# A change to a kernel

A Trainium2 kernel in Tile. Each change is traced through the code before it is run; then its result is given, and at the end why.

## The inputs

The reference program's inputs, by name, type and shape:

~~~text
x: float32 [512, 512]
src: int32 [16896]
dst: int32 [16896]
edge_type_2: int32 [16896]
L0_gnn_Wq: float32 [512, 512]
L0_gnn_bq: float32 [512]
L0_gnn_Wk: float32 [512, 512]
L0_gnn_bk: float32 [512]
L0_gnn_Wv: float32 [512, 512]
L0_gnn_bv: float32 [512]
L0_gnn_Wo: float32 [512, 512]
L0_gnn_bo: float32 [512]
L0_gnn_W1: float32 [512, 1024]
L0_gnn_b1: float32 [1024]
L0_gnn_W2: float32 [1024, 512]
L0_gnn_b2: float32 [512]
L0_gnn_g1: float32 [512]
L0_gnn_be1: float32 [512]
L0_gnn_g2: float32 [512]
L0_gnn_be2: float32 [512]
L1_gnn_lin_W: float32 [512, 512]
L1_gnn_lin_b: float32 [512]
L1_gnn_lin_a: float32 [512]
L1_gnn_conv_W1: float32 [2, 512, 512]
L1_gnn_conv_b1: float32 [2, 512]
L1_gnn_conv_a: float32 [2]
L1_gnn_conv_W2: float32 [2, 512, 512]
L1_gnn_conv_b2: float32 [2, 512]
L1_gnn_bn_gamma: float32 [2, 512]
L1_gnn_bn_beta: float32 [2, 512]
L2_gnn_W: float32 [512, 512]
L2_gnn_b: float32 [512]
L3_gnn_basis1: float32 [30, 512, 512]
L3_gnn_att1: float32 [2, 30]
L3_gnn_gate_w1: float32 [2, 512, 1]
L3_gnn_root1: float32 [512, 512]
L3_gnn_bias1: float32 [512]
L3_gnn_basis2: float32 [30, 512, 512]
L3_gnn_att2: float32 [2, 30]
L3_gnn_gate_w2: float32 [2, 512, 1]
L3_gnn_root2: float32 [512, 512]
L3_gnn_bias2: float32 [512]
~~~

## The kernel

This version passes the check below.

~~~python
from contextlib import ExitStack
import concourse.bass as bass
import concourse.tile as tile
from concourse import mybir
from concourse.masks import make_identity
from concourse._compat import with_exitstack
F32 = mybir.dt.float32
F16 = mybir.dt.float16
BF16 = mybir.dt.bfloat16
I32 = mybir.dt.int32
F32R = mybir.dt.float32r
AF = mybir.ActivationFunctionType
ALU = mybir.AluOpType
AX = mybir.AxisListType
P = 128
N = 512
D = 512
T = N // P
E = 16896
NCH = E // P
H = 8
HD = D // H
NB = 30
KB = NB * T
RB = 4
G = 16
FEW = 4095
LESS = 2.0 ** -12
MARGIN = 2
SIGNED = (14, 24, 24, 24)
BEHIND = 6
AHEAD = 4
EPS = 1e-5
SLOPE = 0.01
FAR = -1e30
HALF = 1984 * LESS
ROUND = 1.5 * 2.0 ** 23
BQ, BK, B1, CB1, CB2, GAM, BET, GW1, GW2, NCOL = 0, 4, 8, 16, 24, 32, 40, 48, 56, 64
CA, AT1, AT2, NSC = 0, 2, 62, 122
ROWS = ["bv", "bo", "g1", "be1", "b2", "g2", "be2", "lin_b", "lin_a", "l2_b", "bias1", "bias2"]
class Stream:
    def __init__(self, loads, ahead):
        self.loads, self.tiles, self.at, self.ahead = loads, [], 0, ahead
        self.start(ahead)
    def start(self, upto):
        while len(self.tiles) < min(upto, len(self.loads)):
            self.tiles.append(self.loads[len(self.tiles)]())
    def take(self):
        self.at += 1
        self.start(self.at + self.ahead - 1)
        return self.tiles[self.at - 1]
@with_exitstack
def gnn_kernel(ctx: ExitStack, tc: tile.TileContext, out: bass.AP, a: dict):
    nc = tc.nc
    const = ctx.enter_context(tc.tile_pool(name="const", bufs=1))
    small = ctx.enter_context(tc.tile_pool(name="small", bufs=2))
    work = ctx.enter_context(tc.tile_pool(name="work", bufs=1))
    wpool = ctx.enter_context(tc.tile_pool(name="w", bufs=3))
    rpool = ctx.enter_context(tc.tile_pool(name="rows", bufs=5))
    spool = ctx.enter_context(tc.tile_pool(name="sums", bufs=2))
    bpool = ctx.enter_context(tc.tile_pool(name="basis", bufs=AHEAD))
    pbas = ctx.enter_context(tc.tile_pool(name="pbas", bufs=1, space=bass.MemoryType.PSUM))
    edges = ExitStack()
    psum = [edges.enter_context(tc.tile_pool(name="psum", bufs=1, space=bass.MemoryType.PSUM))]
    turn = [["ao", "ao", "ps"], 0]
    def bank(tag):
        return psum[-1].tile([P, 512], F32, tag=tag, name=tag, bufs={"cnt": 2, "ao": 2, "ps": 1, "acc": 4, "pr": 2, "pg": 1}[tag])
    def ps():
        turn[1] += 1
        return bank(turn[0][turn[1] % len(turn[0])])
    def big(tag):
        return work.tile([P, T, 512], F32, tag=tag, name="big" + tag)
    def nat(ap):
        return ap.rearrange("(k p) f -> p k f", p=P)
    ep = edges.enter_context(tc.tile_pool(name="edges", bufs=1))
    op = edges.enter_context(tc.tile_pool(name="onehot", bufs=BEHIND + 1))
    raw = ExitStack()
    rp = raw.enter_context(tc.tile_pool(name="raw", bufs=1))
    idx = rp.tile([P, 3, P], I32, name="idx")
    idx2 = rp.tile([NCH - P, 3, P], I32, name="idx2")
    for i, name in enumerate(("dst", "src", "edge_type_2")):
        nc.sync.dma_start(idx[:, i, :], a[name][0:P * P].rearrange("(c p) -> c p", p=P))
        nc.sync.dma_start(idx2[:, i, :], a[name][P * P:E].rearrange("(c p) -> c p", p=P))
    x = const.tile([P, T, D], F32, name="x")
    for t in range(T):
        nc.scalar.dma_start(x[:, t, :], a["x"][t * P:(t + 1) * P, :])
    ident = const.tile([P, P], F32, name="ident")
    make_identity(nc, ident)
    share = NCH // T
    span = [(max(0, share * t - MARGIN), min(NCH, share * t + share + MARGIN)) for t in range(T)]
    tiles_of = [[t for t in range(T) if span[t][0] <= c < span[t][1]] for c in range(NCH)]
    lim = rp.tile([P, 2, NCH], F32, name="lim")
    for c0 in range(NCH):
        if c0 and tiles_of[c0] == tiles_of[c0 - 1]:
            continue
        c1 = next((c for c in range(c0, NCH) if tiles_of[c] != tiles_of[c0]), NCH)
        nc.gpsimd.memset(lim[:, 0, c0:c1], float(P * tiles_of[c0][0]))
        nc.gpsimd.memset(lim[:, 1, c0:c1], float(P * tiles_of[c0][-1] + P))
    cols = const.tile([P, NCOL], F32, name="cols")
    nc.gpsimd.dma_start(cols, a["cols"])
    scal = const.tile([P, NSC], F32, name="scal")
    nc.gpsimd.dma_start(scal, a["scal"].to_broadcast([P, NSC]))
    it = rp.tile([P, N], I32, name="it")
    nc.gpsimd.iota(it, pattern=[[1, N]], base=0, channel_multiplier=0)
    Bc = [const.tile([P, T, N], F32, name=f"Bc{r}") for r in range(2)]
    zero = ep.tile([P, 512], F16, name="zero")
    nc.gpsimd.memset(zero, 0.0)
    apart = const.tile([P, T, N], BF16, name="apart")
    nc.gpsimd.memset(apart, 1.0)
    def w_load(ap, queue=nc.gpsimd):
        def load():
            t = wpool.tile([P, T, 512], F32, tag="w", name="w")
            queue.dma_start(t, nat(ap))
            return t
        return load
    weights = Stream(
        [w_load(a[n], nc.sync) for n in ("Wq", "Wk", "Wv")] + [w_load(a["Wo"])]
        + [w_load(a["W1"][:, 512 * i:512 * i + 512]) for i in range(2)]
        + [w_load(a["W2"][512 * i:512 * i + 512, :]) for i in range(2)]
        + [w_load(a["lin_WT"])]
        + [w_load(a[n][l]) for l in range(2) for n in ("conv_W1T", "conv_W2T")]
        + [w_load(a[n]) for n in ("l2_W", "root1", "root2")],
        2,
    )
    def row_load(i):
        def load():
            t = rpool.tile([P, 512], F32, tag="row", name="row")
            nc.gpsimd.dma_start(t, a["rows"][i:i + 1, :].to_broadcast([P, 512]))
            return t
        return load
    rows = Stream([row_load(i) for i in range(len(ROWS))], 4)
    def basis_load(l, n, g):
        def load():
            t = bpool.tile([KB, RB, 512], F32, tag="basis", name="basis")
            of = a[f"basis{l + 1}"].rearrange("b (q n j g) o -> (b q) n j g o", q=T, j=4, g=RB)
            nc.sync.dma_start(t, of[:, n, :, g, :])
            return t
        return load
    bases = Stream([basis_load(l, n, g) for l in range(2) for n in range(P // G) for g in range(RB)], 0)
    bases.ahead = AHEAD
    dram = ctx.enter_context(tc.tile_pool(name="dram", bufs=1, space=bass.MemoryType.DRAM))
    summed = [dram.tile([P // G, P, 512], F32, name=f"summed{l}") for l in range(2)]
    wide = [const.tile([P, 64], F32, name=f"wide{l}") for l in range(2)]
    sums = []
    def basis_step(n=1):
        for _ in range(n):
            if bases.at == 2 * P // RB:
                return
            l, at = divmod(bases.at, P // RB)
            t = bases.take()
            n, g = divmod(at, RB)
            if g == 0:
                sums[:] = [pbas.tile([P, 512], F32, tag="bas", name="bas")]
            for j in range(4):
                tc.keep_in_program_order(nc.tensor.matmul(
                    sums[0][32 * j:32 * j + 32, :], lhsT=wide[l][:KB, 24 - 8 * g:56 - 8 * g],
                    rhs=t[:, j, :], start=(g == 0), stop=(g == RB - 1)))
            if g == RB - 1:
                o = spool.tile([P, 512], F32, tag="sums", name="sums")
                nc.scalar.copy(o, sums[0])
                nc.scalar.dma_start(summed[l][n], o)
    def wrel_load(l, r):
        def load():
            t = late.tile([P, T, 512], F32, tag="wrel", name="wrel", bufs=2)
            of = summed[l].rearrange("n (x m) o -> (n x) m o", m=2 * T)
            nc.gpsimd.dma_start(t, of[:, T * r:T * r + T, :])
            return t
        return load
    eps = const.tile([P, 1], F32, name="eps")
    nc.vector.memset(eps, EPS)
    ones = const.tile([P, 1], F32, name="ones")
    nc.vector.memset(ones, 1.0)
    def select():
        vi = rp.tile([P, NB], I32, name="vi")
        nc.gpsimd.iota(vi, pattern=[[-T, NB]], base=0, channel_multiplier=1)
        qi = rp.tile([P, T], I32, name="qi")
        nc.gpsimd.iota(qi, pattern=[[1, T]], base=0, channel_multiplier=0)
        v = rp.tile([P, NB], F32, name="v")
        nc.vector.tensor_copy(v, vi)
        q4 = rp.tile([P, T], F32, name="q4")
        nc.vector.tensor_copy(q4, qi)
        low = rp.tile([P, NB], F32, name="low")
        nc.vector.tensor_scalar(low, v, 0.0, None, op0=ALU.is_ge)
        sel = rp.tile([P, NB], F32, name="sel")
        nc.vector.scalar_tensor_tensor(sel, v, float(T - 1), low, op0=ALU.is_le, op1=ALU.mult)
        pick = rp.tile([P, 5, NB], F32, name="pick")
        nc.vector.tensor_mul(pick[:, 0, :], v, sel)
        att = scal[:, AT1:AT1 + 4 * NB].rearrange("p (x b) -> p x b", b=NB)
        nc.vector.tensor_mul(pick[:, 1:5, :], att, sel[:, None, :].to_broadcast([P, 4, NB]))
        got = rp.tile([P, 5], F32, name="got")
        nc.vector.tensor_reduce(got, pick, AX.X, ALU.add)
        isq = rp.tile([P, T], F32, name="isq")
        nc.vector.tensor_scalar(isq, q4, got[:, 0:1], None, op0=ALU.is_equal)
        for l in range(2):
            nc.gpsimd.memset(wide[l], 0.0)
            for r in range(2):
                at = 1 + 2 * l + r
                nc.vector.tensor_scalar(wide[l][:, 24 + T * r:24 + T * r + T], isq, got[:, at:at + 1], None,
                                        op0=ALU.mult)
    def product(p, pairs):
        for i, (lhsT, rhs) in enumerate(pairs):
            nc.tensor.matmul(p, lhsT=lhsT, rhs=rhs, start=(i == 0), stop=(i == len(pairs) - 1))
    def ts(i):
        return slice(i * P, (i + 1) * P)
    def on(ins):
        return tc.keep_in_program_order(ins)
    def flip(src, s, dst=None):
        p = ps()
        for k in range(T):
            nc.tensor.transpose(p[:, ts(k)], src[:, s, ts(k)], ident)
        p = p.rearrange("q (k n) -> q k n", k=T)
        if dst is None:
            return p
        nc.scalar.copy(dst[:, :, ts(s)], p)
    def stat(name, n=1):
        return small.tile([P, n], F32, name=name, bufs=3)
    def stats(v):
        st = stat("st", 6)
        nc.vector.bn_stats(st, v)
        mv = stat("mv", 2)
        nc.vector.bn_aggr(mv, st)
        sd = stat("sd")
        nc.scalar.activation(sd, mv[:, 1:2], AF.Sqrt, bias=eps)
        rstd = stat("rstd")
        nc.vector.reciprocal(rstd, sd)
        return mv[:, 0:1], rstd
    def norm_relu(to, v):
        mean, rstd = stats(v)
        nm = stat("nm")
        nc.vector.tensor_scalar(nm, mean, rstd, -1.0, op0=ALU.mult, op1=ALU.mult)
        nc.scalar.activation(to, v, AF.Relu, bias=nm, scale=rstd)
    def norm_affine(v, g, b):
        mean, rstd = stats(v)
        nc.vector.scalar_tensor_tensor(v, v, mean, g, op0=ALU.subtract, op1=ALU.mult)
        nc.vector.scalar_tensor_tensor(v, v, rstd, b, op0=ALU.mult, op1=ALU.add)
    far_off = const.tile([P, P], BF16, name="far_off")
    nc.vector.tensor_scalar(far_off, ident, FAR, None, op0=ALU.mult)
    deg = const.tile([P, T], F32, name="deg")
    iot = ep.tile([P, N], F16, name="iot")
    nc.vector.tensor_copy(iot, it)
    key = ep.tile([P, 4, NCH], F32, name="key")
    p = ps()
    pk = p[:, :3 * NCH].rearrange("p (i c) -> p i c", i=3)
    for ix, c0 in ((idx, 0), (idx2, P)):
        n = ix.shape[0]
        kn = rp.tile([n, 3, P], F32, name=f"kn{c0}")
        nc.vector.tensor_copy(kn, ix)
        for i in range(3):
            nc.tensor.transpose(pk[:, i, c0:c0 + n], kn[:, i, :], ident[:n, :n])
    nc.vector.tensor_copy(key[:, 0:2, :], pk[:, 0:2, :])
    nc.vector.tensor_scalar(key[:, 2, :], pk[:, 2, :], 0.0, LESS, op0=ALU.is_equal, op1=ALU.max)
    nc.vector.tensor_scalar(key[:, 3, :], key[:, 1, :], -1.0, 0.5, op0=ALU.mult, op1=ALU.add)
    stray = ep.tile([P, NCH], F32, name="stray")
    flag = const.tile([1, 1], I32, name="flag")
    few = const.tile([1, 1], I32, name="few")
    def look_for_strays():
        over = rp.tile([P, NCH], F32, name="over")
        nc.vector.tensor_tensor(stray, key[:, 0, :], lim[:, 0, :], ALU.is_lt)
        nc.vector.tensor_tensor(over, key[:, 0, :], lim[:, 1, :], ALU.is_ge)
        nc.vector.tensor_add(stray, stray, over)
        some = rp.tile([P, 1], F32, name="some")
        nc.vector.tensor_reduce(some, stray, AX.X, ALU.max)
        p = ps()
        nc.tensor.matmul(p[0:1, 0:1], lhsT=some, rhs=ones, start=True, stop=True)
        nc.vector.tensor_copy(flag, p[0:1, 0:1])
    strayed = dram.tile([2, P, T * N], F32, name="strayed")
    def count_strays():
        far = ep.tile([P, 3, NCH], F32, name="far")
        for r in range(2):
            nc.vector.scalar_tensor_tensor(far[:, r, :], key[:, 0, :], 1.0, stray, op0=ALU.add, op1=ALU.mult)
            kind = small.tile([P, N], F32, name="u")
            nc.vector.tensor_scalar(kind[:, :NCH], key[:, 2, :], 1.0, None, op0=(ALU.is_equal, ALU.not_equal)[r])
            nc.vector.tensor_mul(far[:, r, :], far[:, r, :], kind[:, :NCH])
            nc.vector.memset(Bc[r], 0.0)
        nc.vector.tensor_scalar(far[:, 2, :], key[:, 1, :], 1.0, None, op0=ALU.add)
        nc.vector.tensor_scalar(far, far, -1.0, None, op0=ALU.add)
        with tc.For_i(0, NCH, 1):
            hs = op.tile([P, N], F16, name="hs")
            nc.vector.tensor_scalar(hs, iot, far[:, 2, 0:1], None, op0=ALU.is_equal)
            for t in range(T):
                for r in range(2):
                    hd = op.tile([P, 2 * P], F16, name="hd")
                    nc.vector.tensor_scalar(hd[:, :P], iot[:, ts(t)], far[:, r, 0:1], None, op0=ALU.is_equal)
                    p = bank("ps")
                    nc.tensor.matmul(p, lhsT=hd[:, :P], rhs=hs, start=True, stop=True)
                    nc.vector.tensor_add(Bc[r][:, t, :], Bc[r][:, t, :], p)
            step = small.tile([P, N], F32, name="u")[:, :3 * (NCH - 1)].rearrange("p (i c) -> p i c", i=3)
            nc.vector.tensor_copy(step, far[:, :, 1:])
            nc.vector.tensor_copy(far[:, :, :NCH - 1], step)
        for t in range(T):
            some = small.tile([P, N], F32, name="u")
            nc.vector.tensor_add(some, Bc[0][:, t, :], Bc[1][:, t, :])
            nc.vector.tensor_scalar(apart[:, t, :], some, 0.0, None, op0=ALU.is_equal)
        for r in range(2):
            nc.gpsimd.dma_start(strayed[r], Bc[r].rearrange("p t n -> p (t n)"))
    look_for_strays()
    strays = nc.values_load(flag[0:1, 0:1])
    with tc.If(strays > 0):
        count_strays()
    bases.start(AHEAD)
    made = {}
    made["h"], made["hT"] = big("A"), big("B")
    for t in range(T):
        norm_relu(made["h"][:, t, :], x[:, t, :])
    for t in range(T):
        flip(made["h"], t, made["hT"])
    def project_T(at, tag, name):
        w = weights.take()
        o = made[name] = big(tag)
        for m in range(T):
            p = ps()
            product(p, [(w[:, k, ts(m)], made["hT"][:, k, :]) for k in range(T)])
            nc.scalar.activation(o[:, m, :], p, AF.Identity, bias=cols[:, at + m:at + m + 1])
            yield
    def project_v():
        w = weights.take()
        v = made["v"] = big("E")
        bv = rows.take()
        for t in range(T):
            p = ps()
            for k in range(T):
                on(nc.tensor.matmul(p, lhsT=made["hT"][:, k, ts(t)], rhs=w[:, k, :], start=(k == 0), stop=(k == T - 1)))
            on(nc.vector.tensor_add(v[:, t, :], p, bv))
            yield
    signed = [{c0 + i for i in range(c1 - c0) if (i + 1) * SIGNED[t] // (c1 - c0) > i * SIGNED[t] // (c1 - c0)}
              for t, (c0, c1) in enumerate(span)]
    bank_of = {}
    for t in range(T):
        for c in range(*span[t]):
            bank_of.setdefault(c, 0 if c in signed[t] else 1)
    in_bank = [[[c for c in range(*span[t]) if bank_of[c] == b] for b in range(2)] for t in range(T)]
    assert all(len(cs) <= 31 for pair in in_bank for cs in pair)
    kept = {}
    def rows_of(c, keep=on):
        if c in kept:
            return
        w = P * len(tiles_of[c])
        both = "2" if w > P else ""
        hd = op.tile([P, 2 * P], F16, name="hd", tag="hd" + both, bufs=4 if both else BEHIND + 1)
        keep(nc.vector.tensor_scalar(hd[:, :w], iot[:, P * tiles_of[c][0]:P * tiles_of[c][0] + w], key[:, 0, c:c + 1],
                                     key[:, 2, c:c + 1], op0=ALU.is_equal, op1=ALU.mult))
        hs = op.tile([P, N], F16, name="hs", tag="hs" + both, bufs=4 if both else BEHIND + 1)
        if bank_of[c] == 0:
            keep(nc.scalar.activation(hs, iot, AF.Sign, bias=key[:, 3, c:c + 1]))
        else:
            keep(nc.vector.tensor_scalar(hs, iot, key[:, 1, c:c + 1], None, op0=ALU.is_equal))
        kept[c] = hd, hs
    def count(c, t, cnt, keep=on):
        hd, hs = kept[c] if t < tiles_of[c][-1] else kept.pop(c)
        b = bank_of[c]
        keep(nc.tensor.matmul(cnt[b], lhsT=hd[:, ts(t - tiles_of[c][0])], rhs=hs,
                              start=(c == in_bank[t][b][0]), stop=(c == in_bank[t][b][-1])))
    def counted(t, cnt):
        left = ep.tile([P, N + 1], F32, name="left")
        on(nc.scalar.copy(left[:, 1:], cnt[0]))
        on(nc.scalar.activation(left[:, 0:1], cnt[0][:, N - 1:N], AF.Copy, scale=-1.0))
        on(nc.scalar.copy(Bc[1][:, t, :], cnt[1]))
        on(nc.vector.tensor_sub(Bc[0][:, t, :], cnt[0], left[:, :N]))
        for held in (cnt[1], Bc[0][:, t, :]):
            on(nc.vector.scalar_tensor_tensor(apart[:, t, :], held, 0.0, apart[:, t, :],
                                              op0=ALU.is_equal, op1=ALU.mult))
    def typed(t, rest):
        for b in range(2):
            v, u = Bc[b][:, t, :], rest[b][:, t, :]
            tc.keep_in_program_order(
                nc.vector.tensor_scalar(u, v, (0.5, 1.0)[b], -HALF, op0=ALU.mult, op1=ALU.add))
            nc.vector.tensor_scalar(v, u, ROUND, -ROUND, op0=ALU.add, op1=ALU.add)
            nc.vector.tensor_sub(u, u, v)
        nc.vector.tensor_add(rest[0][:, t, :], rest[0][:, t, :], rest[1][:, t, :])
        nc.vector.tensor_add(Bc[0][:, t, :], Bc[0][:, t, :], Bc[1][:, t, :])
        nc.vector.tensor_scalar(Bc[1][:, t, :], rest[0][:, t, :], 1 / LESS, 2 * HALF / LESS, op0=ALU.mult, op1=ALU.add)
    def transposed(t):
        total = small.tile([P, N], F32, name="u")
        nc.vector.tensor_add(total, Bc[0][:, t, :], Bc[1][:, t, :])
        loops = small.tile([P, N], F32, name="z")
        nc.scalar.activation(loops, total, AF.Copy, accum_out=deg[:, t:t + 1])
        p = ps()
        for s in range(T):
            nc.tensor.transpose(p[:, ts(s)], total[:, ts(s)], ident)
        nc.scalar.copy(Cl[:, :, ts(t)], p.rearrange("p (s n) -> p s n", s=T))
        nc.vector.tensor_add(Cl[:, t, ts(t)], Cl[:, t, ts(t)], ident)
    NH = N // 2
    ao = {}
    pool = []
    def heads():
        for q in range(2):
            for b in range(2):
                for i in range(2):
                    yield 4 * q + 2 * b + i, 2 * q + i, b
    class Block:
        def __init__(self, part, mt):
            self.part, self.mt, self.ns = part, mt, slice(part * NH, (part + 1) * NH)
        def scores(self):
            qT, kT = made["q"], made["k"]
            self.sc = pool[0].tile([P, H, NH], F32, name="sc")
            for q in range(2):
                p = psum[0].tile([P, 2, 2, NH], F32, tag="sc", name="psc", bufs=1)
                for b in range(2):
                    on(nc.tensor.matmul(
                        p[:, b], lhsT=far_off, rhs=apart[:, self.mt, None, self.ns].to_broadcast([P, 2, NH]),
                        start=True, stop=False))
                for i in range(2):
                    for b in range(2):
                        bs = slice(HD * b, HD * b + HD)
                        on(nc.tensor.matmul(p[:, b, i, :], lhsT=kT[bs, 2 * q + i, ts(self.mt)],
                                            rhs=qT[bs, 2 * q + i, self.ns], start=False, stop=(i == 1)))
                on(nc.scalar.copy(self.sc[:, 4 * q:4 * q + 4, :], p.rearrange("p b i n -> p (b i) n")))
        def shift(self):
            sc = self.sc
            half = pool[0].tile([P, H // 2, NH], F32, name="half", bufs=1)
            on(nc.vector.tensor_max(half, sc[:, 0:4, :], sc[:, 4:8, :]))
            on(nc.vector.tensor_max(half[:, 0:2, :], half[:, 0:2, :], half[:, 2:4, :]))
            on(nc.vector.tensor_max(half[:, 0, :], half[:, 0, :], half[:, 1, :]))
            on(nc.vector.tensor_sub(sc, sc, half[:, 0:1, :].to_broadcast([P, H, NH])))
            on(nc.scalar.activation(sc, sc, AF.Exp, scale=HD ** -0.5))
        def sums(self):
            self.total = bank("ps")[:, :NH]
            for j in range(H):
                on(nc.tensor.matmul(self.total, lhsT=ident, rhs=self.sc[:, j, :], start=(j == 0), stop=(j == H - 1)))
        def weigh(self):
            rec = pool[0].tile([P, NH], F32, name="rec", bufs=2)
            on(nc.vector.reciprocal(rec, self.total))
            on(nc.vector.tensor_mul(self.sc, self.sc, rec[:, None, :].to_broadcast([P, H, NH])))
        def values(self):
            part, mt = self.part, self.mt
            if mt == 0:
                ao[part] = [bank(("ao", "cnt")[part]) for _ in range(2)]
                for j in range(2):
                    on(nc.tensor.matmul(ao[part][j], lhsT=zero[:, :P], rhs=zero, start=True, stop=False))
            for s, hp, b in heads():
                on(nc.tensor.matmul(
                    ao[part][hp // 2][HD * b:HD * b + HD, hp % 2 * NH:hp % 2 * NH + NH],
                    lhsT=made["v"][:, mt, (2 * hp + b) * HD:(2 * hp + b + 1) * HD], rhs=self.sc[:, s, :],
                    start=False, stop=False))
            if mt == T - 1:
                for j in range(2):
                    on(nc.tensor.matmul(ao[part][j], lhsT=zero[:, :P], rhs=zero, start=False, stop=True))
                    on(nc.scalar.copy(aoT[:, 2 * j:2 * j + 2, self.ns],
                                      ao[part][j].rearrange("p (i n) -> p i n", i=2)))
    def chain(*gens):
        for g in gens:
            yield from g
    def advance(gen, n=1):
        for _ in range(n):
            next(gen, None)
    proj = chain(project_T(BQ, "C", "q"), project_T(BK, "D", "k"))
    cnt = [bank("cnt") for _ in range(2)]
    for n, c in enumerate(range(*span[0])):
        rows_of(c, lambda ins: ins)
        count(c, 0, cnt, lambda ins: ins)
        if n == 11:
            select()
            raw.close()
            pool.append(edges.enter_context(tc.tile_pool(name="attn", bufs=3)))
        if n % 4 == 3:
            advance(proj)
        if n % 6 == 4 and n > 16:
            basis_step()
    for _ in proj:
        pass
    counted(0, cnt)
    proj_v = project_v()
    advance(proj_v)
    blocks = [Block(part, mt) for part in range(2) for mt in range(T)]
    blocks[0].scores()
    ahead = [(t, c) for t in range(1, T) for c in range(*span[t])]
    for _, c in ahead[:BEHIND]:
        rows_of(c)
    for n, (t, c) in enumerate(ahead):
        at = c - span[t][0]
        if at == 0:
            cnt = [bank("cnt") for _ in range(2)]
        count(c, t, cnt)
        if n + BEHIND < len(ahead):
            rows_of(ahead[n + BEHIND][1])
        if t > 1 and at == 1:
            blocks[t - 2].weigh()
        if at == 8:
            blocks[t - 1].shift()
        if t == 1 and at in (2, 12):
            advance(proj_v)
        if t == 2 and at == 12:
            advance(proj_v)
        if t > 1 and at == 15:
            blocks[t - 2].values()
        if at == 22:
            blocks[t - 1].sums()
        if at in (5, 18, 30):
            basis_step()
        if c == span[t][1] - 1:
            counted(t, cnt)
            basis_step(2)
            blocks[t].scores()
            turn[0] = ["ps"]
    aoT = big("B")
    for j in range(3, 8):
        if j > 3:
            blocks[j - 2].values()
        if j + 1 < len(blocks):
            blocks[j + 1].scores()
        else:
            basis_step(1)
        blocks[j].shift()
        basis_step(1)
        blocks[j - 1].weigh()
        blocks[j].sums()
    blocks[7].weigh()
    blocks[6].values()
    basis_step(2)
    blocks[7].values()
    edges.close()
    psum.append(ctx.enter_context(tc.tile_pool(name="psum2", bufs=1, space=bass.MemoryType.PSUM)))
    turn[0] = ["pr", "pr", "pg"]
    late = ctx.enter_context(tc.tile_pool(name="late", bufs=1))
    Cl = late.tile([P, T, N], F32, name="Cl")
    h = made["h"]
    def rounded(counts, tag):
        r = late.tile([P, T, N], F32R, tag=tag, name=tag)
        for t in range(T):
            nc.gpsimd.tensor_copy(r[:, t, :], counts[:, t, :])
        return counts, r
    def parts(hi, lo):
        return [late.tile([P, T, 512], F32R, tag=t, name=t) if t in "FG" else
                work.tile([P, T, 512], F32R, tag=t, name="big" + t) for t in (hi, lo)]
    def f32(v):
        return v.bitcast(F32)
    def exactly(emit):
        with tc.If(made["few"] > 0) as branch:
            emit(lambda v: v, 1)
        with branch.Else():
            emit(f32, 0)
    def settle(l, h2T, m, xn):
        if l == 0:
            p = flip(h2T, m)
            nc.scalar.copy(xn[0][:, :, ts(m)], p)
            nc.vector.tensor_sub(xn[1][:, :, ts(m)], p, f32(xn[0][:, :, ts(m)]))
        else:
            nc.vector.tensor_add(x[:, :, ts(m)], x[:, :, ts(m)], flip(h2T, m))
    w = weights.take()
    bo, g1, be1 = (rows.take() for _ in range(3))
    h1, h1T = big("C"), big("D")
    for t in range(T):
        p = ps()
        product(p, [(aoT[:, k, ts(t)], w[:, k, :]) for k in range(T)])
        v = h1[:, t, :]
        nc.vector.tensor_add(v, p, bo)
        nc.vector.tensor_add(v, v, h[:, t, :])
        norm_affine(v, g1, be1)
        if t:
            flip(h1, t - 1, h1T)
            basis_step(1)
    rest = [late.tile([P, T, N], F32, tag="wrel", name="rest", bufs=2) for _ in range(2)]
    for t in range(T):
        typed(t, rest)
    strays = nc.values_load(flag[0:1, 0:1], engines=[mybir.EngineType.Pool])
    with tc.If(strays > 0):
        for r in range(2):
            for t in range(T):
                some = late.tile([P, N], F32, name="some")
                nc.gpsimd.dma_start(some, strayed[r, :, t * N:(t + 1) * N])
                nc.gpsimd.tensor_add(Bc[r][:, t, :], Bc[r][:, t, :], some)
    w = [weights.take(), weights.take()]
    ff = [big("E"), big("B")]
    for half in range(2):
        ns = slice(half * NH, (half + 1) * NH)
        for i in range(2):
            for m in range(T):
                p = ps()
                product(p[:, :NH], [(w[i][:, k, ts(m)], h1T[:, k, ns]) for k in range(T)])
                at = B1 + T * i + m
                nc.scalar.activation(ff[i][:, m, ns], p[:, :NH], AF.Relu, bias=cols[:, at:at + 1])
                if half == 0 and i == 0 and m == 2:
                    flip(h1, T - 1, h1T)
            basis_step(1 + i)
    w = [weights.take(), weights.take()]
    b2, g2, be2 = (rows.take() for _ in range(3))
    y, hT = big("A"), big("D")
    for t in range(T):
        p = ps()
        product(p, [(ff[i][:, k, ts(t)], w[i][:, k, :]) for i in range(2) for k in range(T)])
        v = y[:, t, :]
        nc.vector.tensor_add(v, p, b2)
        nc.vector.tensor_add(v, v, h1[:, t, :])
        norm_affine(v, g2, be2)
        nc.vector.tensor_add(x[:, t, :], x[:, t, :], v)
        norm_relu(v, x[:, t, :])
        if t > 1:
            flip(y, t - 2, hT)
        transposed(t)
        basis_step(1)
    high = small.tile([P, T], F32, name="high", bufs=1)
    nc.vector.tensor_scalar(high, deg, float(FEW - 1), None, op0=ALU.is_gt)
    p = ps()
    nc.tensor.matmul(p[0:1, 0:T], lhsT=ones, rhs=high, start=True, stop=True)
    sum4 = small.tile([P, 1], F32, name="sum4", bufs=1)
    nc.vector.tensor_reduce(sum4[0:1, :], p[0:1, 0:T], AX.X, ALU.add)
    nc.vector.tensor_scalar(few, sum4[0:1, :], 0.0, None, op0=ALU.is_equal)
    sd = stat("sd4", T)
    nc.scalar.activation(sd, deg, AF.Sqrt, bias=ones)
    dinv = const.tile([P, T], F32, name="dinv")
    nc.vector.reciprocal(dinv, sd)
    made["few"] = nc.values_load(few[0:1, 0:1], engines=[mybir.EngineType.PE])
    Clx = rounded(Cl, "R0")
    w = weights.take()
    lin_b, lin_a = rows.take(), rows.take()
    xn = parts("C", "F")
    acc = [bank("acc") for _ in range(T)]
    def gather(ks):
        def emit(f, c):
            for k in ks:
                for m in range(T):
                    for i in range(2):
                        nc.tensor.matmul(acc[m], lhsT=f(xn[i][:, k, ts(m)]), rhs=Clx[c][:, k, :],
                                         start=(k == 0 and i == 0), stop=(k == T - 1 and i == 1))
        exactly(emit)
    for t in range(T):
        if t == 3:
            flip(y, 3, hT)
            gather((0,))
        p = ps()
        product(p, [(hT[:, k, ts(t)], w[:, k, :]) for k in range(T)])
        if t == 0:
            flip(y, 2, hT)
        z = small.tile([P, 512], F32, name="z")
        nc.vector.tensor_add(z, p, lin_b)
        u = small.tile([P, 512], F32, name="u")
        nc.vector.scalar_tensor_tensor(u, z, 0.0, lin_a, op0=ALU.min, op1=ALU.mult)
        nc.vector.scalar_tensor_tensor(u, z, 0.0, u, op0=ALU.max, op1=ALU.add)
        nc.scalar.copy(xn[0][:, t, :], u)
        nc.vector.tensor_sub(xn[1][:, t, :], u, f32(xn[0][:, t, :]))
        basis_step(t % 2)
    gather((1, 2, 3))
    for l in range(2):
        aT = big("E")
        if l:
            acc = [bank("acc") for _ in range(T)]
            def emit(f, c):
                for m in range(T):
                    product(acc[m], [(f(xn[i][:, k, ts(m)]), Clx[c][:, k, :]) for k in range(T) for i in range(2)])
            exactly(emit)
        for m in range(T):
            p = acc[m]
            if m % 2:
                nc.vector.tensor_copy(aT[:, m, :], p)
            else:
                nc.scalar.copy(aT[:, m, :], p)
        w = weights.take()
        h1T = big("B")
        for m in range(T):
            p = ps()
            product(p, [(w[:, k, ts(m)], aT[:, k, :]) for k in range(T)])
            at = CB1 + T * l + m
            z = small.tile([P, 512], F32, name="z")
            nc.scalar.activation(z, p, AF.Identity, bias=cols[:, at:at + 1])
            u = small.tile([P, 512], F32, name="u")
            nc.vector.tensor_scalar(u, z, 0.0, scal[:, CA + l:CA + l + 1], op0=ALU.min, op1=ALU.mult)
            nc.vector.scalar_tensor_tensor(h1T[:, m, :], z, 0.0, u, op0=ALU.max, op1=ALU.add)
            basis_step(m % 2)
        w = weights.take()
        h2T = big("D")
        if l == 0:
            xn = parts("A", "G")
        for m in range(T):
            p = ps()
            product(p, [(w[:, k, ts(m)], h1T[:, k, :]) for k in range(T)])
            at = CB2 + T * l + m
            v = h2T[:, m, :]
            nc.scalar.activation(v, p, AF.Identity, bias=cols[:, at:at + 1])
            mean, rstd = stats(v)
            at = T * l + m
            sg = stat("sg")
            nc.vector.tensor_mul(sg, rstd, cols[:, GAM + at:GAM + at + 1])
            off = stat("off")
            nc.vector.tensor_mul(off, mean, sg)
            nc.vector.tensor_sub(off, cols[:, BET + at:BET + at + 1], off)
            nc.scalar.activation(v, v, AF.Relu, bias=off, scale=sg)
            if m > 1:
                settle(l, h2T, m - 2, xn)
            basis_step(m % 2)
        if l == 0:
            settle(l, h2T, 2, xn)
            basis_step(2)
            settle(l, h2T, 3, xn)
        else:
            basis_step(1)
            settle(l, h2T, 2, xn)
            basis_step(2)
            settle(l, h2T, 3, xn)
            basis_step(2)
    h, hT = big("A"), big("B")
    w = weights.take()
    hs = parts("C", "F")
    for t in range(T):
        norm_relu(h[:, t, :], x[:, t, :])
    for t in range(T):
        flip(h, t, hT)
        p = ps()
        product(p, [(hT[:, k, ts(t)], w[:, k, :]) for k in range(T)])
        nc.scalar.activation(hs[0][:, t, :], p, AF.Copy, scale=dinv[:, t:t + 1])
        nc.vector.scalar_tensor_tensor(hs[1][:, t, :], p, dinv[:, t:t + 1], f32(hs[0][:, t, :]),
                                       op0=ALU.mult, op1=ALU.subtract)
        basis_step(t % 2)
    l2_b, bias = rows.take(), rows.take()
    h = big("D")
    for t in range(T):
        p = ps()
        def emit(f, c):
            product(p, [(Clx[c][:, k, ts(t)], f(hs[i][:, k, :])) for k in range(T) for i in range(2)])
        exactly(emit)
        z = small.tile([P, 512], F32, name="z")
        nc.vector.scalar_tensor_tensor(z, p, dinv[:, t:t + 1], l2_b, op0=ALU.mult, op1=ALU.add)
        u = small.tile([P, 512], F32, name="u")
        nc.vector.scalar_tensor_tensor(u, z, SLOPE, z, op0=ALU.mult, op1=ALU.max)
        nc.vector.tensor_add(x[:, t, :], x[:, t, :], u)
        norm_relu(h[:, t, :], x[:, t, :])
        basis_step(t % 2)
    class Layer:
        def __init__(self, l, h, hT):
            self.h, self.hT, self.root = h, hT, weights.take()
            self.gw = cols[:, (GW1, GW2)[l]:(GW1, GW2)[l] + 8]
            self.gates = bank("pg")
            self.out = []
        def look(self, t):
            flip(self.h, t, self.hT)
            product(self.gates[:, 2 * t:2 * t + 2],
                    [(self.hT[:, k, ts(t)], self.gw[:, 2 * k:2 * k + 2]) for k in range(T)])
        def begin(self, t):
            self.out.append(bank("acc"))
            for k in range(T):
                nc.tensor.matmul(self.out[t], lhsT=self.hT[:, k, ts(t)], rhs=self.root[:, k, :],
                                 start=(k == 0), stop=False)
        def messages(self, tg, tu):
            gate = small.tile([P, T, 2], F32, name="gate")
            nc.scalar.activation(gate.rearrange("p t r -> p (t r)"), self.gates[:, :2 * T], AF.Sigmoid)
            g = [parts(*tags) for tags in tg]
            for r in range(2):
                for t in range(T):
                    v, by = self.h[:, t, :], gate[:, t, r:r + 1]
                    nc.scalar.activation(g[r][0][:, t, :], v, AF.Copy, scale=by)
                    nc.vector.scalar_tensor_tensor(g[r][1][:, t, :], v, by, f32(g[r][0][:, t, :]),
                                                   op0=ALU.mult, op1=ALU.subtract)
            self.uT = []
            turn[0] = ["pr", "pr", "pg"]
            for r in range(2):
                o = big(tu[r])
                for m in range(T):
                    p = ps()
                    def emit(f, c):
                        product(p, [(f(g[r][i][:, k, ts(m)]), Bcx[r][c][:, k, :])
                                    for k in range(T) for i in range(2)])
                    exactly(emit)
                    if m % 2:
                        nc.vector.tensor_copy(o[:, m, :], p)
                    else:
                        nc.scalar.copy(o[:, m, :], p)
                self.uT.append(o)
            turn[0] = ["pr"]
        def end(self, t, wrel):
            for r in range(2):
                for k in range(T):
                    nc.tensor.matmul(self.out[t], lhsT=self.uT[r][:, k, ts(t)], rhs=wrel[r][:, k, :],
                                     start=False, stop=(r == 1 and k == T - 1))
            return self.out[t]
    Bcx = [rounded(Bc[0], "R0"), rounded(Bc[1], "R1")]
    turn[0] = ["pr"]
    first = Layer(0, h, big("E"))
    first.look(0)
    first.look(1)
    first.begin(0)
    first.look(2)
    basis_step(1)
    first.look(3)
    for t in range(1, T):
        first.begin(t)
    first.messages(("AB", "GF"), "CD")
    basis_step(2 * P // RB)
    bias2 = rows.take()
    for t in range(T):
        nc.vector.tensor_add(x[:, t, :], x[:, t, :], bias2)
    wrel = [wrel_load(0, r)() for r in range(2)]
    second = Layer(1, big("A"), big("B"))
    for t in range(T):
        p = first.end(t, wrel)
        v = second.h[:, t, :]
        nc.vector.tensor_add(v, p, bias)
        nc.scalar.activation(v, v, AF.Relu)
        if t:
            second.look(t - 1)
        if t > 1:
            second.begin(t - 2)
    second.look(3)
    for t in (2, 3):
        second.begin(t)
    wrel = [wrel_load(1, r)() for r in range(2)]
    second.messages(("EF", "GD"), "CE")
    for t in range(T):
        p = second.end(t, wrel)
        o = small.tile([P, 512], F32, name="u")
        nc.vector.tensor_add(o, p, x[:, t, :])
        nc.sync.dma_start(out[ts(t), :], o)
_WHOLE = {"Wq": "L0_gnn_Wq", "Wk": "L0_gnn_Wk", "Wv": "L0_gnn_Wv", "Wo": "L0_gnn_Wo", "W1": "L0_gnn_W1",
          "W2": "L0_gnn_W2", "l2_W": "L2_gnn_W", "basis1": "L3_gnn_basis1", "basis2": "L3_gnn_basis2",
          "root1": "L3_gnn_root1", "root2": "L3_gnn_root2", "x": "x", "src": "src", "dst": "dst",
          "edge_type_2": "edge_type_2"}
_ROWS = {"bv": "L0_gnn_bv", "bo": "L0_gnn_bo", "g1": "L0_gnn_g1", "be1": "L0_gnn_be1", "b2": "L0_gnn_b2",
         "g2": "L0_gnn_g2", "be2": "L0_gnn_be2", "lin_b": "L1_gnn_lin_b", "lin_a": "L1_gnn_lin_a",
         "l2_b": "L2_gnn_b", "bias1": "L3_gnn_bias1", "bias2": "L3_gnn_bias2"}
_COLS = ["L0_gnn_bq", "L0_gnn_bk", "L0_gnn_b1", "L1_gnn_conv_b1", "L1_gnn_conv_b2", "L1_gnn_bn_gamma",
         "L1_gnn_bn_beta"]
def kernel(**inputs):
    import numpy as np
    import concourse.bacc as bacc
    from concourse.bass_utils import run_bass_kernel_spmd
    i = {k: np.asarray(v) for k, v in inputs.items()}
    laid = {k: i[v] for k, v in _WHOLE.items()}
    laid["lin_WT"] = i["L1_gnn_lin_W"].T
    laid["conv_W1T"] = i["L1_gnn_conv_W1"].transpose(0, 2, 1)
    laid["conv_W2T"] = i["L1_gnn_conv_W2"].transpose(0, 2, 1)
    laid["rows"] = np.stack([i[_ROWS[n]] for n in ROWS])
    over_p = [i[n].reshape(-1, P).T for n in _COLS]
    over_p += [i[f"L3_gnn_gate_w{l}"].reshape(2, T, P).transpose(2, 1, 0).reshape(P, 2 * T) for l in (1, 2)]
    laid["cols"] = np.concatenate(over_p, axis=1)
    laid["scal"] = np.concatenate(
        [i[n].reshape(-1) for n in ("L1_gnn_conv_a", "L3_gnn_att1", "L3_gnn_att2")])[None, :]
    nc = bacc.Bacc("TRN2", target_bir_lowering=False, num_devices=1)
    arrays, args = {}, {}
    for name, v in laid.items():
        v = np.ascontiguousarray(v)
        arrays[f"in_{name}"] = v
        args[name] = nc.dram_tensor(f"in_{name}", v.shape, mybir.dt.from_np(v.dtype), kind="ExternalInput").ap()
    res = nc.dram_tensor("res", (N, D), F32, kind="ExternalOutput").ap()
    with tile.TileContext(nc) as tc:
        gnn_kernel(tc, res, args)
    r = run_bass_kernel_spmd(nc, [arrays], core_ids=[0])
    return r.results[0]["res"]
~~~

## The check

Each version is built for the chip and then run in the instruction-level simulator with its race detector on. The run must end, and the outputs must be finite and agree with the reference within bounds. A version can fail by a data race, a semaphore race, a deadlock, NaN or inf, wrong values, a read of memory that it has not written, or a refusal by the build. The simulator fills memory that was never written with NaN and refuses most reads of bytes that still belong to an earlier tile. Tile gives a tile its slot at its first write; tiles of one tag take their slots in the order in which the code first writes them, while other ready work may be reordered; a deadlock over slots is found when the kernel is built.

## Change 1, to the kernel above

~~~diff
--- before.py
+++ after.py
@@ -27,7 +27,7 @@
 FEW = 4095
 LESS = 2.0 ** -12
 MARGIN = 2
-SIGNED = (14, 24, 24, 24)
+SIGNED = (18, 18, 18, 18)
 BEHIND = 6
 AHEAD = 4
 EPS = 1e-5
@@ -62,9 +62,13 @@
     pbas = ctx.enter_context(tc.tile_pool(name="pbas", bufs=1, space=bass.MemoryType.PSUM))
     edges = ExitStack()
     psum = [edges.enter_context(tc.tile_pool(name="psum", bufs=1, space=bass.MemoryType.PSUM))]
-    turn = [["ao", "ao", "ps"], 0]
+    turn = [["sc", "sc", "ps"], 0]
+    def pair():
+        return psum[0].tile([P, 2, 2, N // 2], F32, tag="sc", name="psc", bufs=2)
     def bank(tag):
-        return psum[-1].tile([P, 512], F32, tag=tag, name=tag, bufs={"cnt": 2, "ao": 2, "ps": 1, "acc": 4, "pr": 2, "pg": 1}[tag])
+        if tag == "sc":
+            return pair()[:, 0].rearrange("p i n -> p (i n)")
+        return psum[-1].tile([P, 512], F32, tag=tag, name=tag, bufs={"ao": 2, "ps": 1, "acc": 4, "pr": 2, "pg": 1}[tag])
     def ps():
         turn[1] += 1
         return bank(turn[0][turn[1] % len(turn[0])])
@@ -103,7 +107,7 @@
     it = rp.tile([P, N], I32, name="it")
     nc.gpsimd.iota(it, pattern=[[1, N]], base=0, channel_multiplier=0)
     Bc = [const.tile([P, T, N], F32, name=f"Bc{r}") for r in range(2)]
-    zero = ep.tile([P, 512], F16, name="zero")
+    zero = ep.tile([P, P], F16, name="zero")
     nc.gpsimd.memset(zero, 0.0)
     apart = const.tile([P, T, N], BF16, name="apart")
     nc.gpsimd.memset(apart, 1.0)
@@ -265,7 +269,7 @@
         nc.vector.tensor_copy(flag, p[0:1, 0:1])
     strayed = dram.tile([2, P, T * N], F32, name="strayed")
     def count_strays():
-        far = ep.tile([P, 3, NCH], F32, name="far")
+        far = ep.tile([P, N + 1], F32, name="left")[:, :3 * NCH].rearrange("p (i c) -> p i c", i=3)
         for r in range(2):
             nc.vector.scalar_tensor_tensor(far[:, r, :], key[:, 0, :], 1.0, stray, op0=ALU.add, op1=ALU.mult)
             kind = small.tile([P, N], F32, name="u")
@@ -279,10 +283,10 @@
             nc.vector.tensor_scalar(hs, iot, far[:, 2, 0:1], None, op0=ALU.is_equal)
             for t in range(T):
                 for r in range(2):
-                    hd = op.tile([P, 2 * P], F16, name="hd")
-                    nc.vector.tensor_scalar(hd[:, :P], iot[:, ts(t)], far[:, r, 0:1], None, op0=ALU.is_equal)
+                    hd = op.tile([P, P], F16, name="hd")
+                    nc.vector.tensor_scalar(hd, iot[:, ts(t)], far[:, r, 0:1], None, op0=ALU.is_equal)
                     p = bank("ps")
-                    nc.tensor.matmul(p, lhsT=hd[:, :P], rhs=hs, start=True, stop=True)
+                    nc.tensor.matmul(p, lhsT=hd, rhs=hs, start=True, stop=True)
                     nc.vector.tensor_add(Bc[r][:, t, :], Bc[r][:, t, :], p)
             step = small.tile([P, N], F32, name="u")[:, :3 * (NCH - 1)].rearrange("p (i c) -> p i c", i=3)
             nc.vector.tensor_copy(step, far[:, :, 1:])
@@ -309,8 +313,9 @@
         o = made[name] = big(tag)
         for m in range(T):
             p = ps()
-            product(p, [(w[:, k, ts(m)], made["hT"][:, k, :]) for k in range(T)])
-            nc.scalar.activation(o[:, m, :], p, AF.Identity, bias=cols[:, at + m:at + m + 1])
+            for k in range(T):
+                on(nc.tensor.matmul(p, lhsT=w[:, k, ts(m)], rhs=made["hT"][:, k, :], start=(k == 0), stop=(k == T - 1)))
+            on(nc.scalar.activation(o[:, m, :], p, AF.Identity, bias=cols[:, at + m:at + m + 1]))
             yield
     def project_v():
         w = weights.take()
@@ -336,7 +341,7 @@
             return
         w = P * len(tiles_of[c])
         both = "2" if w > P else ""
-        hd = op.tile([P, 2 * P], F16, name="hd", tag="hd" + both, bufs=4 if both else BEHIND + 1)
+        hd = op.tile([P, w], F16, name="hd", tag="hd" + both, bufs=4 if both else BEHIND + 1)
         keep(nc.vector.tensor_scalar(hd[:, :w], iot[:, P * tiles_of[c][0]:P * tiles_of[c][0] + w], key[:, 0, c:c + 1],
                                      key[:, 2, c:c + 1], op0=ALU.is_equal, op1=ALU.mult))
         hs = op.tile([P, N], F16, name="hs", tag="hs" + both, bufs=4 if both else BEHIND + 1)
@@ -394,7 +399,7 @@
             qT, kT = made["q"], made["k"]
             self.sc = pool[0].tile([P, H, NH], F32, name="sc")
             for q in range(2):
-                p = psum[0].tile([P, 2, 2, NH], F32, tag="sc", name="psc", bufs=1)
+                p = pair()
                 for b in range(2):
                     on(nc.tensor.matmul(
                         p[:, b], lhsT=far_off, rhs=apart[:, self.mt, None, self.ns].to_broadcast([P, 2, NH]),
@@ -418,15 +423,15 @@
             for j in range(H):
                 on(nc.tensor.matmul(self.total, lhsT=ident, rhs=self.sc[:, j, :], start=(j == 0), stop=(j == H - 1)))
         def weigh(self):
-            rec = pool[0].tile([P, NH], F32, name="rec", bufs=2)
+            rec = pool[0].tile([P, NH], F32, name="rec", bufs=1)
             on(nc.vector.reciprocal(rec, self.total))
             on(nc.vector.tensor_mul(self.sc, self.sc, rec[:, None, :].to_broadcast([P, H, NH])))
         def values(self):
             part, mt = self.part, self.mt
             if mt == 0:
-                ao[part] = [bank(("ao", "cnt")[part]) for _ in range(2)]
+                ao[part] = [bank("ao") for _ in range(2)]
                 for j in range(2):
-                    on(nc.tensor.matmul(ao[part][j], lhsT=zero[:, :P], rhs=zero, start=True, stop=False))
+                    on(nc.tensor.matmul(ao[part][j], lhsT=zero, rhs=zero[:, 0:1].to_broadcast([P, 512]), start=True, stop=False))
             for s, hp, b in heads():
                 on(nc.tensor.matmul(
                     ao[part][hp // 2][HD * b:HD * b + HD, hp % 2 * NH:hp % 2 * NH + NH],
@@ -434,7 +439,7 @@
                     start=False, stop=False))
             if mt == T - 1:
                 for j in range(2):
-                    on(nc.tensor.matmul(ao[part][j], lhsT=zero[:, :P], rhs=zero, start=False, stop=True))
+                    on(nc.tensor.matmul(ao[part][j], lhsT=zero, rhs=zero[:, 0:1].to_broadcast([P, 512]), start=False, stop=True))
                     on(nc.scalar.copy(aoT[:, 2 * j:2 * j + 2, self.ns],
                                       ao[part][j].rearrange("p (i n) -> p i n", i=2)))
     def chain(*gens):
@@ -443,70 +448,51 @@
     def advance(gen, n=1):
         for _ in range(n):
             next(gen, None)
-    proj = chain(project_T(BQ, "C", "q"), project_T(BK, "D", "k"))
-    cnt = [bank("cnt") for _ in range(2)]
-    for n, c in enumerate(range(*span[0])):
-        rows_of(c, lambda ins: ins)
-        count(c, 0, cnt, lambda ins: ins)
+    proj = chain(project_T(BQ, "C", "q"), project_T(BK, "D", "k"), project_v())
+    blocks = [Block(part, mt) for part in range(2) for mt in range(T)]
+    order = [(t, c) for t in range(T) for c in range(*span[t])]
+    products = (4, 12, 22, 34, 43, 52, 62, 71, 84, 96, 108, 126)
+    groups = (27, 38, 48, 57, 67, 76, 86, 93, 102, 112, 119, 132, 139)
+    begun = {77: lambda: blocks[0].scores(), 84: lambda: blocks[0].shift(), 98: lambda: blocks[1].scores(),
+             104: lambda: blocks[0].sums(), 110: lambda: blocks[1].shift()}
+    loose = lambda ins: ins
+    for n, (t, c) in enumerate(order):
+        at = c - span[t][0]
+        keep = on if n > 10 else loose
+        if at == 0:
+            cnt = [bank("ao") for _ in range(2)]
+        if n == 0:
+            for _, ahead in order[:BEHIND]:
+                rows_of(ahead, keep)
+        count(c, t, cnt, keep)
+        if n + BEHIND < len(order):
+            rows_of(order[n + BEHIND][1], keep)
         if n == 11:
             select()
             raw.close()
-            pool.append(edges.enter_context(tc.tile_pool(name="attn", bufs=3)))
-        if n % 4 == 3:
+            pool.append(edges.enter_context(tc.tile_pool(name="attn", bufs=4)))
+            turn[0] = ["ps"]
+        if c == span[t][1] - 1:
+            counted(t, cnt)
+        if n in products:
             advance(proj)
-        if n % 6 == 4 and n > 16:
+        if n in groups:
             basis_step()
+        begun.get(n, lambda: None)()
     for _ in proj:
         pass
-    counted(0, cnt)
-    proj_v = project_v()
-    advance(proj_v)
-    blocks = [Block(part, mt) for part in range(2) for mt in range(T)]
-    blocks[0].scores()
-    ahead = [(t, c) for t in range(1, T) for c in range(*span[t])]
-    for _, c in ahead[:BEHIND]:
-        rows_of(c)
-    for n, (t, c) in enumerate(ahead):
-        at = c - span[t][0]
-        if at == 0:
-            cnt = [bank("cnt") for _ in range(2)]
-        count(c, t, cnt)
-        if n + BEHIND < len(ahead):
-            rows_of(ahead[n + BEHIND][1])
-        if t > 1 and at == 1:
-            blocks[t - 2].weigh()
-        if at == 8:
-            blocks[t - 1].shift()
-        if t == 1 and at in (2, 12):
-            advance(proj_v)
-        if t == 2 and at == 12:
-            advance(proj_v)
-        if t > 1 and at == 15:
-            blocks[t - 2].values()
-        if at == 22:
-            blocks[t - 1].sums()
-        if at in (5, 18, 30):
-            basis_step()
-        if c == span[t][1] - 1:
-            counted(t, cnt)
-            basis_step(2)
-            blocks[t].scores()
-            turn[0] = ["ps"]
     aoT = big("B")
-    for j in range(3, 8):
-        if j > 3:
-            blocks[j - 2].values()
+    for j, block in enumerate(blocks):
+        block.weigh()
+        if j + 2 < len(blocks):
+            blocks[j + 2].scores()
+        if j:
+            blocks[j - 1].values()
+        basis_step(1 if j + 2 < len(blocks) else 3)
         if j + 1 < len(blocks):
-            blocks[j + 1].scores()
-        else:
-            basis_step(1)
-        blocks[j].shift()
-        basis_step(1)
-        blocks[j - 1].weigh()
-        blocks[j].sums()
-    blocks[7].weigh()
-    blocks[6].values()
-    basis_step(2)
+            blocks[j + 1].sums()
+        if j + 2 < len(blocks):
+            blocks[j + 2].shift()
     blocks[7].values()
     edges.close()
     psum.append(ctx.enter_context(tc.tile_pool(name="psum2", bufs=1, space=bass.MemoryType.PSUM)))
~~~

### Trace

1. The diff, hunk by hunk.
 - `SIGNED` becomes 18 for each tile: this alters the split of chunks between the two count banks.
 - PSUM pool: `pair()` makes tag `sc` with bufs=2 (two banks each). `bank("sc")` returns half of a pair, tag `cnt` goes, `turn` starts as `["sc","sc","ps"]`.
 - `zero` shrinks to [P,P].
 - `far` is now a view of a tile named `left`, and the stray `hd` becomes [P,P].
 - `project_T` uses kept matmuls and kept activations.
 - `hd` takes width `w`. `scores` uses `pair()`.
 - `rec` bufs go 2 to 1. `values` uses `ao` for both parts and a broadcast `zero`.
 - The main loop is rewritten: one loop over 144 (t, c) items, with tables `products`, `groups` and `begun`. attn bufs go 3 to 4. The tail loop is rewritten.

2. Loop numbers. NCH = 132 and share = 33, so the spans are 0..34, 31..67, 64..100 and 97..131, of 35, 37, 37 and 35 items. `order` has 144 entries. Tile 0 ends at n=34, tile 1 at n=71, tile 2 at n=108, tile 3 at n=143.

3. Split of banks. 18 signed chunks of 35 or 37 leave 17 or 19 in the other bank, shifted by at most a few shared chunks through `setdefault`. `assert all(len(cs) <= 31 ...)` holds, and each bank has a first and a last chunk for `start` and `stop`. HALF is sized for 31 chunks of 128, so the decoding range is kept.

4. PSUM space. Tags `ao` 2, `ps` 1, `sc` 2×2 = 4 and `pbas` 1 make 8 banks, which is what the Trainium skill's PSUM page gives per partition. The half pair is one bank, 2×256 fp32 = 512, so the matmuls stay inside one bank.

5. SBUF space. New edges pools, padded to 32 B: zero 256, key 2112, iot 1024, stray 544, left 2080 = 6016. One-hots: hd 7×256 = 1792, hs 7×1024 = 7168, hd2 4×512 = 2048, hs2 4×1024 = 4096, sum 15104. attn: sc 4×8192 = 32768, half 4096, rec 1024, sum 37888. Together 59008. The later `late` pool starts from the same base: Cl, wrel×2, R0, R1, F, G = 7×8192 = 57344, plus `some` 2048 = 59392. The base pools come to about 152640, so edges peak near 211648 and late near 212032, under about 208 KiB. The edges sum lies below a sum that already fits, as long as `far` shares the tag `left`. `kind`, `step` and `some` are all named "u" in `small`; separate tags there would add 12288 and overflow, so the name decides the tag.

6. `far` as `left`: 3×132 = 396 of 513 columns, all three rows written before the loop reads them, and last used inside the If. `counted(0)` first writes `left` later. No clash.

7. One-hot slots. At n the code counts c_n and then makes item n+6, so at most seven `hd` are in use, and there are 7 slots. Chunks 31..34 take the four `hd2` slots; they are popped at n=35..38. Chunk 64 is n=68 and is made at n=62, after that pop. Chunk 97 is n=105 and is made at n=99, after 64..67 are popped at n=72..75. `if c in kept: return` skips the second make. The order of slots works.

8. `ao` slots. Two tiles per t, read in `counted(t)`, which is issued before the next `at == 0`. `values` takes `ao` only after the loop; part 0 ends with `blocks[3].values()`, before part 1 opens at block 4. Two slots are enough here.

9. `ps` slots. bufs is 1. From n=11 `turn[0] = ["ps"]`, so each `ps()` is `bank("ps")`. Products read their bank at once: a matmul group, then a kept activation or a kept `tensor_add`. The other user is `sums`: `self.total = bank("ps")[:, :NH]`, whose reader is `nc.vector.reciprocal(rec, self.total)` in `weigh`. Question: does another `ps` tile start between a block's `sums` and its `weigh`?

10. `begun` puts `blocks[0].sums()` at n=104. `blocks[0].weigh()` is the first line of the tail loop, after n=143. `products` contains 108 and 126. The generator yields 12 pieces, and the table has 12 entries: 4, 12, 22, 34 for q; 43, 52, 62, 71 for k; 84, 96, 108, 126 for v. So n=108 emits the third piece of `project_v`, with `p = ps()`, and n=126 the fourth. Both want the single `ps` slot while block 0's `total` still holds it.

11. Can reordering free the slot? The matmul at n=108 is the first write of its tile, so it needs `total` released, which needs the reciprocal. The reciprocal is under `on(...)`, kept in program order on the vector engine. Before it there stands the kept `on(nc.vector.tensor_add(v[:, t, :], p, bv))` of the n=108 piece, which reads that same product. So product waits for slot, slot for reciprocal, reciprocal for `tensor_add`, and `tensor_add` for product: a cycle. The kept count matmuls behind the product, and the `rows_of` writes that need their slots, close a second loop of the same kind.

12. Could first writes be swapped so that the product takes the slot first? Tiles of one tag are first written in code order, and the `sums` matmul at 104 is also kept on the tensor engine ahead of 108. The old loop avoided this: `sums(0)` at t=1, at=22, `weigh(0)` at t=2, at=1, then the next `advance(proj_v)` at t=2, at=12.

13. Remaining places. The tail alone is consistent: `weigh(j)` comes before `sums(j+1)`, and `rec` is used at once inside `weigh`, so one buffer suffices. `sc` in attn has 4 slots for at most three or four live blocks. `select` at n=11 writes `wide` before the first `basis_step` at n=27. The leftover basis steps are drained by `basis_step(2 * P // RB)`. The broadcast `zero` reads a written column.

14. Weighing. One fault was found, and it holds on every schedule: the only `ps` bank is held from n=104 until after the loop while pieces at n=108 and n=126 need it. The scheduler would be expected to find no instruction able to proceed, at build. Forecast: deadlock.

Verdict before the run: it deadlocks (chance of passing: 3 in 100).

### Result

The version deadlocked.

~~~text
DeadlockException: Deadlock detected!
Tile row_1726 (needed by I-1727, InstDMACopy from kernel.py::132) is waiting for a slot of tag 'row' (without tag= or offset=, a tile's tag is its name) of pool 'rows' (bufs=5); all of that tag's slots are held by row_140, row_142, row_144, row_146, row_1724.
Tile w_1905 (needed by I-1906, InstDMACopy from kernel.py::117) is waiting for a slot of tag 'w' (without tag= or offset=, a tile's tag is its name) of pool 'w' (bufs=3); all of that tag's slots are held by w_1722, w_665, w_935.
Tile basis_1190 (needed by I-1191, InstDMACopy from kernel.py::140) is waiting for a slot of tag 'basis' (without tag= or offset=, a tile's tag is its name) of pool 'basis' (bufs=4); all of that tag's slots are held by basis_1001, basis_1078, basis_1149, basis_960.
Tile ps_1115 (needed by I-1116, InstMatmult from kernel.py::327) is waiting for a slot of tag 'ps' (without tag= or offset=, a tile's tag is its name) of pool 'psum' (bufs=1); all of that tag's slots are held by ps_1087.
If the tiles on a line above must be live at the same time, raise bufs= for their tag or give some of them another tag.
  line 818, in kernel: with tile.TileContext(nc) as tc:
~~~

## Trying a fix

Step 10 found it: ps_1087 is likely block 0's `total`, taken at n=104, and ps_1115 is likely the n=108 piece of `project_v`. The 'row', 'w' and 'basis' lines likely follow from it. `sums` must come after the last product, n=126, and before `weigh`.

~~~diff
--- before.py
+++ after.py
@@ -455,5 +455,5 @@
     groups = (27, 38, 48, 57, 67, 76, 86, 93, 102, 112, 119, 132, 139)
     begun = {77: lambda: blocks[0].scores(), 84: lambda: blocks[0].shift(), 98: lambda: blocks[1].scores(),
-             104: lambda: blocks[0].sums(), 110: lambda: blocks[1].shift()}
+             110: lambda: blocks[1].shift(), 128: lambda: blocks[0].sums()}
     loose = lambda ins: ins
     for n, (t, c) in enumerate(order):
~~~

At n=128 all twelve products have released the `ps` bank, and no other `ps` tile starts before `blocks[0].weigh()`. In the tail each `weigh` precedes the next `sums`; four `sc` slots cover blocks 0 to 3, and `values(0)` precedes `scores(4)`. No space is added. What remains is a second fault in the rewritten loop that the deadlock hid, such as a race or a wrong value; none was found. Chance of passing: 85 in 100.

The patched version passed the check.

The patched version passed, so the deadlock is gone and no second one stood behind it; it was not run on a chip. The patch removes the cycle: block 0's `sums` now stands at n=128, 24 counting steps later and behind the last two products. The line could also stand after `for _ in proj:`, before the tail's first `weigh`. That `sums` must come after n=126 was too strict: `sums` at n=104 also breaks the cycle if `blocks[0].weigh()` moves from the tail to a step before the product at n=108. Neither of these two was run.

## Why change 1 failed

The deciding rule is that a bank stays taken until its last reader has run; and here the kept `reciprocal` cannot pass the kept `tensor_add` ahead of it on the vector engine. With `"ps": 1`, no later `ps` tile may then be needed by anything that this reader waits for; here that is the kept `tensor_add` ahead of the kept `reciprocal` on the vector engine. The rule comes from the code (`"ps": 1`, `on`) and the message, whose line 327 is by the hunk headers the matmul of `project_v`. Before the change, `weigh` of block 0 preceded the next `advance(proj_v)`.

On a chip. The build stops while the instructions are being ordered, so no program exists and nothing reaches a chip.

The trace in hindsight. The forecast was right. Steps 9 to 11 decided it, and they hold. The recount agrees: 35+37+37+35 = 144 items, 12 products against 12 pieces, 8 PSUM banks, 152640+59008 = 211648 and 152640+59392 = 212032 bytes.

Step 5 inferred from the space that the name fixes the tag of the tiles called "u"; the message states that without `tag=` or `offset=` a tile's tag is its name. The pass of the patched version supports, at the build, that the space fits, that `far` can stand under `left`, and that the `ao`, one-hot and 4 attention `sc` slots are enough. Step 11's second loop through the one-hot slots is not named in the message, so only likely.

To carry over. When a change moves the first write of a tile away from its last reader, list the later tiles of that tag up to that reader. Where they need more slots than are free, check whether anything that the reader waits for, by data or by kept order, needs one of them.
